# A change to a kernel

A Trainium2 kernel in raw Bass. Each change is traced through the code before it is run; then its result is given, and at the end why.

## The inputs

From the reference program:

~~~python
kernel_name = 'mk_gnn_ffn_d1_gnn_r8_481e9d'
~~~

The reference program's inputs, by name, type and shape:

~~~text
x: float32 [12500, 256]
src: int32 [200000]
dst: int32 [200000]
edge_weight: float32 [200000]
L0_gnn_W1: float32 [256, 256]
L0_gnn_b1: float32 [256]
L0_gnn_W2: float32 [256, 256]
L0_gnn_b2: float32 [256]
L0_ffn_W1: float32 [256, 1024]
L0_ffn_b1: float32 [1024]
L0_ffn_Wg: float32 [1024, 8]
L0_ffn_bg: float32 [8]
L0_ffn_Wd: float32 [8, 1024, 256]
L0_ffn_bd: float32 [8, 256]
~~~

## The kernel

This version passes the check below. Parts that the changes do not touch are left out, as marked.

~~~python
import concourse.bass as bass
from concourse import mybir
from contextlib import ExitStack
P = 128
def bass_gnn_then_routed_ffn(
    nc: bass.Bass,
    x: bass.AP,
    src: bass.AP,
    dst: bass.AP,
    edge_weight: bass.AP,
    gnn_W1: bass.AP,
    gnn_b1: bass.AP,
# ... lines 13 to 16 left out
    ffn_Wg: bass.AP,
    ffn_bg: bass.AP,
    ffn_Wd: bass.AP,
# ... lines 20 to 26 stand in the diff
    HID = ffn_W1.shape[1]
    NX = ffn_Wg.shape[1]
    KC = C // P
    KH = HID // P
    T = 4
    GE = T * P
    W = 96
    SLOTS = 8
    HALF = SLOTS // 2
    ITERS = -(-E // (GE * SLOTS))
    NG = ITERS * SLOTS
    NH = NG // HALF
    NB = -(-N // P)
    LAST = N - (NB - 1) * P
    NPAD = NB * P
    LEAD = 2
    DEPTH = 5
    AGG = NPAD + W
    GCH = -(-NG // P)
    TBL = NG + 8
    FULL_ROWS = E // GE
    LAST_EDGES = E - FULL_ROWS * GE
    BODY = (GCH - 1) * P
    TAILG = NG - BODY
    NT = NB + NX - 1
    QB = 4
    RING = 2 * QB
    LB = 7
    PAY = HID + C
    FAR = float(NT * P)
    PG = P + NX
    PERB = 512 // PG
    FUSED = 2 * PERB
# ... lines 60 to 76 stand in the diff
            return ctx.enter_context(nc.sbuf_tensor(name, shape, dt))
        def ps(name, shape):
            return ctx.enter_context(nc.psum_tensor(name, shape, f32))
        def sem(name):
            return ctx.enter_context(nc.semaphore(name))
        aggT = sb("aggT", [P, KC, AGG])
# ... lines 83 to 89 stand in the diff
        cur = sb("cur", [P, T])
        woff = sb("woff", [P, KWIN + 1])
        regs = sb("regs", [1, NH, 4], i32)
        wins = sb("wins", [1, NG, 2], i32)
        wg1 = sb("wg1", [P, KC, C])
        wg2 = sb("wg2", [P, KC, C])
        w1 = sb("w1", [P, KC, HID])
        identg = sb("identg", [P, KH, PG])
        b1col = sb("b1col", [P, KH])
        brow = sb("brow", [P, 2 * C + NX])
        zb = sb("zb", [P, C])
        ident = sb("ident", [P, P])
# ... lines 102 to 108 stand in the diff
        rstd = sb("rstd", [P, LNB, T])
        nmr = sb("nmr", [P, LNB, T])
        zeros = sb("zeros", [P, KC, P])
# ... lines 112 to 115 left out
        HT = work[:, 0:HID].rearrange("p (k n) -> p k n", k=KH)
        hid = work[:, HID:2 * HID].rearrange("p (k n) -> p k n", k=KH)
        payh = work[:, 2 * HID:3 * HID]
        w0 = 3 * HID
        xnT = work[:, w0:w0 + C].rearrange("p (k n) -> p k n", k=KC)
        xn2, x1, xb = (work[:, w0 + C * n:w0 + C * (n + 1)] for n in (1, 2, 3))
        hout = payh[:, 0:C]
        bstat = sb("bstat", [P, 6])
        bmv = sb("bmv", [P, 2])
        bstd = sb("bstd", [P, 2])
        lgpart = sb("lgpart", [P, 2, NX])
# ... lines 127 to 138 stand in the diff
            v = flat[:, n * RW:(n + 1) * RW]
            return (v if dt is f32 else v.bitcast(dt)).rearrange("p (c e) -> p c e", c=GCH)
        rdst_i, rsrc_i, rwgt, rdst, rsrc, rrel = table(0, i32), table(1, i32), table(2), table(3), table(4), table(5)
        def gvec(n, dt=f32):
            v = flat[:, 6 * RW + n * GCH:6 * RW + (n + 1) * GCH]
            return v if dt is f32 else v.bitcast(dt)
        def grow(n, dt=f32):
            v = work[0:1, n * GCH * P:(n + 1) * GCH * P]
# ... lines 147 to 157 left out
        payx = flat[:, o2 + QB * C:o2 + QB * C + QB * PAY].rearrange("p (b f) -> p b f", b=QB)
# ... lines 159 to 166 left out
        pA = ps("pA", [P, 2, 512])
# ... lines 168 to 171 left out
        pOV = pZ[:, C:C + KC * W]
        pROW = (pC[0:1, 0:NG], pC[0:1, 512:512 + NG], pT[0:1, 0:NG])
        pL = pT[:, 0:2 * NT]
        pF = pC[:, :].rearrange("p (b n) -> p b n", b=2)[:, :, 0:PERB * PG].rearrange("p b (c g) -> p b c g", g=PG)
        pLG = pA[:, 1, KC * W:KC * W + NX]
        block = ctx.enter_context(nc.Block())
# ... lines 178 to 184 stand in the diff
        s_tchain = sem("dve_table_step")
        s_float = sem("edge_rows_float")
        s_tT = sem("table_transposed")
# ... lines 188 to 192 left out
        s_xin = [sem(f"x_loaded_{i}") for i in range(SLOTS)]
        s_xst = [sem(f"xn_stored_{i}") for i in range(SLOTS)]
# ... lines 195 to 199 left out
        s_na = sem("normalised_by_act")
        s_np = sem("normalised_by_pool")
        s_aggclear = sem("aggT_cleared")
# ... lines 203 to 208 stand in the diff
        s_ovS = [sem(f"overflow_S_ready_{l}") for l in range(2)]
        s_ovmm = [sem(f"overflow_multiplied_{l}") for l in range(2)]
        s_ovadd = [sem(f"overflow_added_{l}") for l in range(2)]
        s_ovc = [sem(f"overflow_window_moved_{l}") for l in range(2)]
        s_stage = [sem(f"block_staged_{l}") for l in range(2)]
        s_z = [sem(f"Z_ready_{l}") for l in range(2)]
        s_zexp = [sem(f"Z_exp_ready_{l}") for l in range(2)]
# ... lines 216 to 222 stand in the diff
        s_xb = sem("x_block_loaded")
        s_tick = sem("dve_tick_step")
# ... lines 225 to 233 left out
        s_lgp = sem("logits_parts_ready")
        s_lg = sem("logits_copied")
# ... lines 236 to 242 stand in the diff
        s_oh = sem("choice_ready")
        s_rank = sem("ranks_ready")
# ... lines 245 to 260 left out
        def need(eng, semaphore, value):
            if isinstance(value, int) and value < 1:
                return
            eng.wait_ge(semaphore, value)
        def hold(eng, semaphore, value):
            if isinstance(value, int) and value < 1:
                return
            eng.wait_ge(semaphore, value)
            if not isinstance(value, int):
                eng.sem_inc(s_held[eng.engine], 1)
        class Steps:
            def __init__(self, eng, semaphore):
                self.eng, self.sem, self.base, self.n = eng, semaphore, 0, 0
            def then(self, ins, own=False):
                self.n += 1
                ins.then_inc(self.sem, 1)
                (hold if own else need)(self.eng, self.sem, self.base + self.n)
# ... lines 278 to 285 left out
        def block_of(j):
            return bass.ds(j * -P + (NB - 1) * P, P)
        def flows(k, j):
            return not isinstance(j, int) or j - k < NB
        def half_flags(eng, h):
            v = eng.value_load(regs[0:1, bass.ds(h, 1), 0], min_val=0, max_val=(1 << 17) - 1)
            return v >> 16, (v >> 8) & 255, v & 255
        def overflow_windows(eng, g):
            ws = eng.value_load(wins[0:1, bass.ds(g, 1), 0], min_val=0, max_val=NG * P)
            we = eng.value_load(wins[0:1, bass.ds(g, 1), 1], min_val=0, max_val=NG * P)
            return ws, we
        def ticks(eng, start, end, tick):
            with eng.If(start < end):
# ... lines 299 to 304 stand in the diff
                return x[bass.ds(c * (T * P), T * P), :].rearrange("(t p) f -> p t f", p=P)
            def xn_chunk(c):
                return xn_d[bass.ds(c * (T * P), T * P), :].rearrange("(t p) f -> p t f", p=P)
            AHEAD = SLOTS - 2
            for c in range(2):
                sp.dma_start(rows[:, c, :, :], x_chunk(c)).then_inc(s_xin[c], 16)
            sp.wait_ge(s_rows_clear, 3)
            for to, frm in ((rdst_i, dst), (rsrc_i, src), (rwgt, edge_weight)):
                sp.dma_start(to[:, 0:GCH - 1, :],
                             frm[0:BODY * GE].rearrange("(c p e) -> p c e", p=P, e=GE)).then_inc(s_rows, 16)
                sp.dma_start(to[0:FULL_ROWS - BODY, GCH - 1, :],
                             frm[BODY * GE:FULL_ROWS * GE].rearrange("(p e) -> p e", e=GE)).then_inc(s_rows, 16)
                sp.dma_start(to[FULL_ROWS - BODY:FULL_ROWS - BODY + 1, GCH - 1, 0:LAST_EDGES],
                             frm[FULL_ROWS * GE:E].rearrange("(a e) -> a e", a=1)).then_inc(s_rows, 16)
            for c in range(2, AHEAD):
                sp.dma_start(rows[:, c, :, :], x_chunk(c)).then_inc(s_xin[c], 16)
            for i in runs(sp, LNI):
                for s in range(SLOTS):
                    c = SLOTS * i + s
                    to = (s + AHEAD) % SLOTS
                    if not isinstance(i, int) or c + AHEAD <= LNC:
                        need(sp, s_xst[to], 16 * (i + 1 if s >= 2 else i))
                        if isinstance(i, int) and c + AHEAD == LNC:
                            sp.dma_start(rows[:, to, 0, :], x[LNC * T * P:(NB - 1) * P, :]).then_inc(s_xin[to], 16)
                            sp.dma_start(rows[0:LAST, to, 1, :], x[(NB - 1) * P:N, :]).then_inc(s_xin[to], 16)
                        else:
                            sp.dma_start(rows[:, to, :, :], x_chunk(c + AHEAD)).then_inc(s_xin[to], 16)
# ... lines 332 to 334 left out
                    sp.dma_start(xn_chunk(c), rows[:, s, :, :]).then_inc(s_xst[s], 16)
            sp.wait_ge(s_nd, LNC + 1)
            sp.wait_ge(s_na, LNC + 1)
            sp.dma_start(xn_d[LNC * T * P:(NB - 1) * P, :], rows[:, 0, 0, :]).then_inc(s_xst[0], 16)
            sp.dma_start(xn_d[(NB - 1) * P:N, :], rows[0:LAST, 0, 1, :]).then_inc(s_xst[0], 16)
            for to, frm in ((wg1, gnn_W1), (wg2, gnn_W2), (w1, ffn_W1),
                            (identg[:, :, P:PG], ffn_Wg)):
                sp.dma_start(to[:, :, :], frm.rearrange("(k p) n -> p k n", p=P)).then_inc(s_w, 16)
            for at, frm in ((0, gnn_b1), (C, gnn_b2), (2 * C, ffn_bg)):
                n = frm.shape[0]
                sp.dma_start(brow[:, at:at + n], frm.rearrange("(a n) -> a n", a=1).to_broadcast([P, n]))\
# ... lines 346 to 388 stand in the diff
                             ffn_Wd[:, k * P:(k + 1) * P, :].rearrange("x p c -> p x c")).then_inc(s_wd, 16)
            sp.dma_start(bd, ffn_bd.rearrange("x (a c) -> a (x c)", a=1).to_broadcast([P, NX * C])).then_inc(s_wd, 16)
            sp.wait_ge(s_out[0], 16 * (NT // QB + 1))
            for q in range(1, QB):
                sp.wait_ge(s_out[q], 16 * (NT // QB))
        @block.gpsimd
        def _(pool):
            pool.memset(rdst_i[0:TAILG, GCH - 1, :], N - 1).then_inc(s_rows_clear, 1)
            pool.memset(rsrc_i[0:TAILG, GCH - 1, :], 0).then_inc(s_rows_clear, 1)
            pool.memset(rwgt[0:TAILG, GCH - 1, :], 0.0).then_inc(s_rows_clear, 1)
            pool.memset(ones[:, :], 1.0).then_inc(s_const, 1)
            pool.wait_ge(s_const, 1)
            pool.affine_select(out=ident[:, :], in_=ones[:, :], compare_op=ALU.is_equal, fill=0.0, base=0,
                               pattern=[[-1, P]], channel_multiplier=1).then_inc(s_const, 1)
            pool.affine_select(out=flip[:, :], in_=ones[:, :], compare_op=ALU.is_equal, fill=0.0, base=-(P - 1),
                               pattern=[[1, P]], channel_multiplier=1).then_inc(s_const, 1)
            pool.affine_select(out=before[:, :], in_=ones[:, :], compare_op=ALU.is_gt, fill=0.0, base=0,
# ... lines 406 to 414 stand in the diff
            for i in runs(pool, LNI):
                for s in range(SLOTS):
                    c = SLOTS * i + s
                    hold(pool, s_nmr, c + 1)
# ... lines 419 to 437 stand in the diff
                                .then_inc(s_gath[layer][s], 16)
            for i in runs(pool, NB // (2 * LB)):
                for n in range(2):
                    c = 2 * i + n
                    hold(pool, s_lmm, c - 1)
                    hold(pool, s_in, c + 1)
# ... lines 444 to 451 stand in the diff
                                        bass.IndirectOffsetOnAxis(ids[:, r:r + 1], 0)).then_inc(s_pg[q], 16)
            def scatter(t, q, r):
                hold(pool, s_o, t + 3)
                pool.indirect_dma_start(out, bass.IndirectOffsetOnAxis(ids[:, r:r + 1], 0), obuf[:, q, :],
                                        None, bounds_check=N - 1, oob_is_err=False).then_inc(s_out[q], 16)
            for q in range(QB):
                gather(q, q, q)
            for i in runs(pool, NT // RING):
# ... lines 460 to 466 left out
        def _(act):
            def copy_table(n):
# ... lines 469 to 471 left out
                at = NG - c * P - cnt
# ... lines 473 to 475 left out
            def root(c, par, n):
                act.wait_ge(s_var, c + 1)
                act.activation(std[:, par, 0:n], mv[:, par, 0:n, 1], ACT.Sqrt, bias=epsc[:, :]).then_inc(s_std, 1)
            def normalise(c, slot, par, n):
                act.wait_ge(s_nmr, c + 1)
                for t in range(1, max(n - 1, 2)):
                    last = act.activation(rows[:, slot, t, :], rows[:, slot, t, :], ACT.Identity,
                                          bias=nmr[:, par, t:t + 1], scale=rstd[:, par, t:t + 1])
                last.then_inc(s_na, 1)
            for i in runs(act, LNI):
# ... lines 486 to 491 stand in the diff
                        normalise(c - 1, (s - 1) % SLOTS, (s - 1) % LNB, T)
            root(LNC, 0, LTAIL)
            normalise(LNC - 1, SLOTS - 1, LNB - 1, T)
            normalise(LNC, 0, 0, LTAIL)
            act.wait_ge(s_tcopied, 3 * GCH)
            act.wait_ge(s_const, NCONST)
            act.wait_ge(s_grow, 1)
            act.activation(aggT[:, 1, :], zeros[:, 0, 0:1].to_broadcast([P, AGG]), ACT.Copy).then_inc(s_aggclear, 1)
# ... lines 500 to 505 left out
            def exponent(layer, j):
                act.wait_ge(s_zb[layer], j + 2)
                act.wait_ge(s_elu[layer], j + 1)
# ... lines 509 to 511 left out
            def tick1(j, h):
                if flows(0, j):
                    stage_block(0, j, h)
                exponent(0, j)
# ... lines 516 to 521 stand in the diff
                if flows(1, j):
                    exponent(1, j)
                if flows(2, j):
                    act.wait_ge(s_var2, j + 1)
# ... lines 526 to 532 stand in the diff
                if flows(4, j):
# ... lines 534 to 547 stand in the diff
                tick2(j, None)
            act.wait_ge(s_dlog, 1)
# ... lines 550 to 561 left out
        def _(dve):
# ... lines 563 to 565 left out
            dve.wait_ge(s_const, 3)
            v.tensor_copy(identg[:, :, 0:P], ident[:, :].unsqueeze(1).to_broadcast([P, KH, P])).then_inc(s_const, 1)
            def tables():
                dve.wait_ge(s_rows, 9 * 16)
                parts = ((P, slice(0, GCH - 1)), (TAILG, slice(GCH - 1, GCH)))
                for n, c in parts:
                    v.tensor_copy(rsrc[0:n, c, :], rsrc_i[0:n, c, :]).then_inc(s_float, 1)
                    tc.then(v.tensor_copy(rdst[0:n, c, :], rdst_i[0:n, c, :]))
                LO, HI, D, Q = gvec(0), gvec(1), gvec(2), gvec(3)
                Di, Qi, NVi = gvec(5, i32), gvec(6, i32), gvec(7, i32)
                tc.then(v.memset(flat[:, 6 * RW:6 * RW + 2 * GCH], 0.0))
# ... lines 577 to 582 stand in the diff
                     .then_inc(s_float, 1)
                assert W == 96
# ... lines 585 to 593 left out
            def statistics(c, slot, par, n):
                for t in range(n):
                    last = v.bn_stats(stats[:, par, t, :], rows[:, slot, t, :])
                lnc.then(last, own=True)
                for t in range(n):
                    last = v.bn_aggr(mv[:, par, t, :], stats[:, par, t, :])
                last.then_inc(s_var, 1)
            def scales(c, slot, par, n):
                dve.wait_ge(s_std, c + 1)
                lnc.then(v.reciprocal(rstd[:, par, 0:n], std[:, par, 0:n]))
                v.scalar_tensor_tensor(out=nmr[:, par, 0:n], in0=mv[:, par, 0:n, 0], scalar=-1.0,
                                       in1=rstd[:, par, 0:n], op0=ALU.mult, op1=ALU.mult).then_inc(s_nmr, 1)
# ... lines 606 to 621 left out
            dve.wait_ge(s_xin[0], 16 * (LNI + 2))
            dve.wait_ge(s_na, LNC - (LNB - 1))
            dve.wait_ge(s_np, LNC - (LNB - 1))
            statistics(LNC, 0, 0, LTAIL)
            scales(LNC - 1, SLOTS - 1, LNB - 1, T)
            scales(LNC, 0, 0, LTAIL)
            def stage_idx(layer, h, half):
                v.tensor_copy(idx[:, half, :, :], tsrc[:, :, bass.ds(h * HALF, HALF)].rearrange("p t g -> p g t"))\
                 .then_inc(s_idx[layer], 1)
            dve.wait_ge(s_tcopied, 3 * GCH)
# ... lines 632 to 637 stand in the diff
            tc.then(v.tensor_copy(LOr[:, 0:NG], pROW[0]))
            tc.then(v.tensor_copy(HIr[:, 0:NG], pROW[1]))
            tc.then(v.tensor_copy(NVf[:, 0:NG], pROW[2]))
            tc.then(v.tensor_tensor_scan(INC[:, 0:NG], NVf[:, 0:NG], NVf[:, 0:NG], 0.0, ALU.add, ALU.bypass))
            tc.then(v.tensor_tensor(STA[:, 0:NG], INC[:, 0:NG], NVf[:, 0:NG], ALU.subtract))
            for r, frm in ((0, STA), (1, INC)):
                tc.then(v.tensor_copy(wins[0:1, :, r], frm[:, 0:NG]))
            LO4 = LOr[:, 0:NG].rearrange("o (h g) -> o h g", g=HALF)
# ... lines 646 to 675 left out
            for sm in (s_zb[0], s_zb[1], s_xn2, s_hb, s_elu[0], s_elu[1], s_var2, s_xTc, s_lg):
                dve.sem_inc(sm, 1)
            dve.sem_inc(s_o, 2)
            dve.wait_ge(s_const, NCONST)
            dve.wait_ge(s_tcopied, 3 * GCH)
# ... lines 681 to 683 left out
            def build_S(layer, g, half):
                dve.wait_ge(s_mm[layer], g + (SLOTS - 1))
                for t in range(T):
                    last = v.tensor_scalar(S[:, half, t, :], iota_w[:, :], tdst[:, t, bass.ds(g, 1)],
                                           twgt[:, t, bass.ds(g, 1)], ALU.is_equal, ALU.mult)
                last.then_inc(s_S[layer], 1)
            def overflow(layer, g, base):
                ws, we = overflow_windows(dve, g)
                with dve.If(ws < we):
                    with dve.Fori(ws, we) as w:
                        k = within(w - ws + 1, 1, KWIN)
                        v.tensor_scalar(cur[:, :], tdst[:, :, bass.ds(g, 1)].rearrange("p t g -> p (t g)"),
                                        woff[:, bass.ds(k, 1)], None, ALU.subtract).then_inc(s_ovc[layer], 1)
                        dve.wait_ge(s_ovc[layer], w + 1)
                        for t in range(T):
                            last = v.tensor_scalar(Sov[:, t, :], iota_w[:, :], cur[:, t:t + 1],
                                                   twgt[:, t, bass.ds(g, 1)], ALU.is_equal, ALU.mult)
                        last.then_inc(s_ovS[layer], 1)
                        dve.wait_ge(s_ovmm[layer], w + 1)
                        at = within(base + k * W, 0, N - 1)
# ... lines 704 to 707 left out
            def edges_half(layer, h, with_overflow):
                for u in range(HALF):
                    g = HALF * h + u
                    if u % 2 == 0:
                        pair = dve.value_load(regs[0:1, bass.ds(h, 1), 1 + u // 2], min_val=0,
                                              max_val=(1 << 2 * PACK) - 1)
                        bases = [nc.s_assert_within(one, 0, N - 1, skip_runtime_bounds_check_because=
                                                    "a dst is below the number of nodes")
                                 for one in (pair & ((1 << PACK) - 1), pair >> PACK)]
                    hold(dve, s_add[layer], g + 2)
                    if with_overflow:
                        overflow(layer, g, bases[u % 2])
                    dve.wait_ge(s_mm[layer], g + 1 + SLOTS)
                    to = aggT[:, :, bass.ds(bases[u % 2], W)]
                    v.tensor_tensor(to, to, pA[:, u % 2, 0:KC * W].rearrange("p (k n) -> p k n", k=KC), ALU.add)\
                     .then_inc(s_add[layer], 1)
                    build_S(layer, g + 2, u % 2)
            def z_biased(layer, j):
                dve.wait_ge(s_z[layer], j + 1)
                dve.wait_ge(s_zexp[layer], j + 1)
                dve.wait_ge(s_elu[layer], j + 1)
                v.tensor_tensor(zb[:, :], pZ[:, 0:C], brow[:, layer * C:(layer + 1) * C], ALU.add)\
                 .then_inc(s_zb[layer], 1)
            def elu(layer, j, to):
# ... lines 732 to 738 stand in the diff
            def tick1(j):
                z_biased(0, j)
                elu(0, j, hout).then_inc(s_elu[0], 1)
                if flows(0, j):
                    dve.wait_ge(s_blkclear, j + 1)
            bc = Steps(dve, s_tick)
            def tick2(j):
                bc.base, bc.n = 3 * j, 0
# ... lines 747 to 757 left out
                if flows(1, j):
                    bc.then(elu(1, j, zb[:, :]))
                if flows(2, j):
                    dve.wait_ge(s_std2, j + 2)
                    bc.then(v.reciprocal(bstd[:, 1:2], bstd[:, 0:1]))
                    dve.wait_ge(s_xT, j + 1)
# ... lines 764 to 770 stand in the diff
                    bc.then(v.bn_stats(bstat[:, :], x1), own=True)
                    v.bn_aggr(bmv[:, :], bstat[:, :]).then_inc(s_var2, 1)
                dve.wait_ge(s_payc, j + 2)
                hold(dve, s_log, j + 2)
# ... lines 775 to 778 left out
                v.tensor_tensor(LG[:, bass.ds(j * -1 + (NB - 1 + DEPTH), 1), :].rearrange("p b e -> p (b e)"), lgpart[:, 0, :],
                                lgpart[:, 1, :], ALU.add).then_inc(s_lg, 1)
            for layer in range(2):
                if layer:
# ... lines 783 to 789 stand in the diff
                for half in range(2):
                    build_S(layer, half, half)
                with dve.Fori(0, ITERS) as i:
                    for half in range(2):
                        h = 2 * i + half
                        ovf, start, end = half_flags(dve, h)
                        with dve.If(ovf > 0):
                            edges_half(layer, h, True)
# ... lines 798 to 806 left out
            dve.wait_ge(s_lg, NB + DEPTH + 1)
            dve.wait_ge(s_mm[1], NG + SLOTS)
            lg = LG[:, 0:NB, :]
            DL, EX, SC, OH, CNT, INC, PL = (gate(n) for n in range(7))
# ... lines 811 to 831 left out
            HB = NB // 2
# ... lines 833 to 835 left out
            for e in range(NX):
                last = v.tensor_tensor_scan(INC[:, :, e], CNT[:, :, e], CNT[:, :, e], 0.0, ALU.add, ALU.bypass)
            gc.then(last)
            gc.then(v.tensor_tensor(PL, INC, CNT, ALU.subtract))
            n_e, tiles, ends, starts, first = (zexp[:, 8 * n:8 * n + NX] for n in range(5))
# ... lines 841 to 850 left out
            for n in range(2):
                half = PL[:, n * HB:(n + 1) * HB, :]
# ... lines 853 to 898 left out
            def output(t, q):
                ec = dve.value_load(etab[0:1, bass.ds(t, 1)], min_val=0, max_val=(NX - 1) * C)
                dve.wait_ge(s_y, t + 3)
                v.tensor_tensor(obuf[:, q, :], pA[:, q % 2, 0:C], bd[:, bass.ds(ec, C)], ALU.add).then_inc(s_yb, 1)
                dve.wait_ge(s_yb, t + 1)
                v.scalar_tensor_tensor(out=obuf[:, q, :], in0=obuf[:, q, :], scalar=lists[:, 1, bass.ds(t, 1)],
                                       in1=payx[:, q, HID:PAY], op0=ALU.mult, op1=ALU.add).then_inc(s_o, 1)
# ... lines 906 to 914 left out
            dve.wait_ge(s_out[0], 16 * (NT // QB))
            output(NT - 1, 0)
        @block.tensor
        def _(pe):
            mm = nc.tensor.matmul
            for layer in range(2):
                pe.sem_inc(s_mm[layer], SLOTS)
            pe.wait_ge(s_const, 3)
            pe.wait_ge(s_gvec, 1)
            for c in range(GCH):
                cnt = P if c < GCH - 1 else TAILG
                at = NG - c * P - cnt
                for to, vector in zip(pROW, (gvec(0), gvec(1), gvec(3))):
                    last = mm(to[:, at:at + cnt], vector[0:cnt, c:c + 1], flip[0:cnt, P - cnt:P],
                              start=True, stop=True)
            last.then_inc(s_grow, 1)
            pe.wait_ge(s_float, 2 + GCH)
            pe.wait_ge(s_rows, 9 * 16)
            n = 0
            for rowtable in (rrel, rsrc, rwgt):
                for c in range(GCH):
                    cnt = P if c < GCH - 1 else TAILG
                    need(pe, s_tcopied, n - 1)
                    for t in range(T):
                        at = (n % 2) * 512 + t * P
                        last = mm(pB[:, at:at + cnt], rowtable[0:cnt, c, t * P:(t + 1) * P],
                                  flip[0:cnt, P - cnt:P], start=True, stop=True)
                    last.then_inc(s_tT, 1)
                    n += 1
            pe.wait_ge(s_tcopied, 3 * GCH)
            pe.wait_ge(s_regs, 1)
            pe.wait_ge(s_const, NCONST)
# ... lines 947 to 956 stand in the diff
                wg = (wg1, wg2)[layer]
                pe.wait_ge(s_stage[layer], j + 2)
                pe.wait_ge(s_zb[layer], j + 2)
                for k in range(KC):
                    last = mm(pZ[:, 0:C], stage[:, k, :], wg[:, k, :], start=(k == 0), stop=(k == KC - 1))
                last.then_inc(s_z[layer], 1)
            def tick1(j):
                z_part(0, j)
            def tick2(j):
                if flows(4, j - 1):
                    pe.wait_ge(s_gelu, j + 1)
                pe.wait_ge(s_payc, j + 1)
# ... lines 969 to 972 left out
                for m in range(FUSED, KH):
                    at = C + (m - FUSED) * P
                    last = nc.tensor.transpose(pT[:, at:at + P], HT[:, m, :], ident[:, :])
                last.then_inc(s_hback, 1)
                for m in range(FUSED, KH):
                    last = mm(pLG, HT[:, m, :], identg[:, m, P:PG], start=(m == FUSED), stop=(m == KH - 1))
                last.then_inc(s_log, 1)
                if flows(3, j):
                    pe.wait_ge(s_hb, j + 2)
                    for m in range(KH):
                        for k in range(KC):
                            last = mm(pB[:, m * P:(m + 1) * P], w1[:, k, m * P:(m + 1) * P], xnT[:, k, :],
                                      start=(k == 0), stop=(k == KC - 1))
                    last.then_inc(s_hT, 1)
                if flows(0, j):
                    z_part(1, j)
                if flows(2, j):
                    pe.wait_ge(s_xn2, j + 2)
                    pe.wait_ge(s_payc, j + 2)
                    for k in range(KC):
# ... lines 993 to 1022 stand in the diff
            pe.wait_ge(s_payc, NB + DEPTH + 1)
            pe.wait_ge(s_hb, NB + 5)
            HB = NB // 2
            for to, what in ((pB, before), (pC, ones)):
                for n in range(2):
                    last = mm(to[:, n * 512:n * 512 + HB * NX], what[:, :],
                              gate(3)[:, n * HB:(n + 1) * HB, :].rearrange("p b e -> p (b e)"), start=True, stop=True)
            last.then_inc(s_rank, 1)
            pe.wait_ge(s_xTc, NB + 3)
            for i in runs(pe, NB // (2 * LB)):
                for n in range(2):
                    pe.wait_ge(s_tile, 2 * i + n + 1)
                    pe.wait_ge(s_tgate, 2 * i + n + 1)
                    for k in range(LB):
                        outer = isinstance(i, int)
                        last = mm(pL, lane_is[:, n, k, :], tile_is[:, n, k, :, :].rearrange("p v n -> p (v n)"),
                                  start=(outer and i == 0 and n == 0 and k == 0),
                                  stop=(outer and i > 0 and n == 1 and k == LB - 1))
                    last.then_inc(s_lmm, 1)
            pe.wait_ge(s_wd, 16 * (KH + 1))
            pe.wait_ge(s_etr, 1)
            def transpose_tile(i, q):
                pe.wait_ge(s_pg[q], 16 * (i + 1))
                for m in range(KH):
                    last = nc.tensor.transpose((pB, pC)[q % 2][:, m * P:(m + 1) * P],
                                               payx[:, q, m * P:(m + 1) * P], ident[:, :])
                last.then_inc(s_eT, 1)
            def expert(t, q):
# ... lines 1051 to 1054 left out
                for m in range(KH):
                    last = mm(pA[:, q % 2, 0:C], HTx[:, q % 2, m, :], wdk[:, m, bass.ds(ec, C)],
                              start=(m == 0), stop=(m == KH - 1))
                last.then_inc(s_y, 1)
# ... lines 1059 to 1082 left out
~~~

## The check

Each version is built for the chip and then run in the instruction-level simulator with its race detector on. The run must end, and the outputs must be finite and agree with the reference within bounds. A version can fail by a data race, a semaphore race, a deadlock, NaN or inf, wrong values, a read of memory that it has not written, or a refusal by the build. The simulator fills memory that was never written with NaN and refuses most reads of bytes that still belong to an earlier tile.

## Change 1, to the kernel above

~~~diff
--- before.py
+++ after.py
@@ -20,7 +20,7 @@
     ffn_bd: bass.AP,
     out: bass.AP,
 ):
-    f32, i32 = mybir.dt.float32, mybir.dt.int32
+    f32, i32, i16, u8 = mybir.dt.float32, mybir.dt.int32, mybir.dt.int16, mybir.dt.uint8
     ALU, ACT, AX = mybir.AluOpType, mybir.ActivationFunctionType, mybir.AxisListType
     N, C = x.shape
     E = dst.shape[0]
@@ -60,17 +60,24 @@
     EPS = 1e-5
     PACK = 14
     KWIN = (N - 1) // W
+    XT = T - 1
+    XSP, XACT, XREGS = 88, 40, 32
+    XPAD = 2 * SLOTS
+    ROWB = 4 * C
     LNC = NB // T
     LNI = LNC // SLOTS
     LNB = 4
     LTAIL = NB - LNC * T
     assert NH - 1 + LEAD >= NB
+    assert N < (1 << 15) and XSP + XACT == P and FULL_ROWS >= NG - SLOTS and NG - SLOTS == BODY
     assert SLOTS == 2 * HALF and HALF == 4 and NB < 256 and NPAD < (1 << PACK)
     assert NB % (2 * LB) == 0 and C + (KH - FUSED) * P <= 512 and 0 < TAILG <= 32 and FULL_ROWS > BODY
     assert LNC == LNI * SLOTS and SLOTS % LNB == 0 and 3 * GCH <= LNC and LTAIL == 2 and NT % RING == 1 and NH < P
     xn_d = nc.dram_tensor("xn_scratch", [N, C], f32, kind="Internal").ap()
-    h1_d = nc.dram_tensor("h1_scratch", [NPAD, C], f32, kind="Internal").ap()
-    pay_d = nc.dram_tensor("pay_scratch", [NPAD, PAY], f32, kind="Internal").ap()
+    h1_d = nc.dram_tensor("h1_scratch", [NPAD + P, C], f32, kind="Internal").ap()
+    pay_d = nc.dram_tensor("pay_scratch", [NPAD + DEPTH * P, PAY], f32, kind="Internal").ap()
+    xp_d = nc.dram_tensor("x_padded", [NPAD, C], f32, kind="Internal").ap()
+    xoff_d = nc.dram_tensor("row_offsets", [XPAD + NG, P], i32, kind="Internal").ap()
     ctx = ExitStack()
     with ctx:
         def sb(name, shape, dt=f32):
@@ -83,7 +90,7 @@
         rows = sb("rows", [P, SLOTS, T, C])
         tdst = sb("tdst", [P, T, TBL])
         twgt = sb("twgt", [P, T, TBL])
-        tsrc = sb("tsrc", [P, T, TBL])
+        tsrc = sb("tsrc", [P, T, TBL], i16)
         idx = sb("idx", [P, 2, HALF, T], i32)
         S = sb("S", [P, 2, T, W])
         Sov = sb("Sov", [P, T, W])
@@ -102,7 +109,6 @@
         flip = sb("flip", [P, P])
         ones = sb("ones", [P, P])
         before = sb("before", [P, P])
-        iota_w = sb("iota_w", [P, W])
         stats = sb("stats", [P, LNB, T, 6])
         mv = sb("mv", [P, LNB, T, 2])
         std = sb("std", [P, LNB, T])
@@ -127,12 +133,14 @@
         LG = sb("LG", [P, NB + DEPTH, NX])
         epsc = sb("epsc", [P, 1])
         prefer = sb("prefer", [P, NX])
-        tnum = sb("tnum", [P, NT])
         iota_p = sb("iota_p", [P, P])
+        iota_w, tnum = iota_p[:, 0:W], iota_p[:, 0:NT]
         node = sb("node", [P, NB])
         lists = sb("lists", [P, 2, NT])
         ids = sb("ids", [P, RING], i32)
         etab = sb("etab", [1, NT], i32)
+        xrow = sb("xrow", [P, C])
+        xoff = [sb(f"xoff_{e}", [1, n], i32) for e, n in (("sp", XSP), ("act", XACT))]
         flat = aggT[:, :, :].rearrange("p k n -> p (k n)")
         RW = GCH * GE
         def table(n, dt=f32):
@@ -178,7 +186,7 @@
         s_held = {e.engine: sem(f"held_{n}") for n, e in
                   (("sync", nc.sync), ("pool", nc.gpsimd), ("dve", nc.vector), ("act", nc.scalar))}
         s_const = sem("constants_ready")
-        NCONST = 12
+        NCONST = 10
         s_rows_clear = sem("edge_rows_padded")
         s_rows = sem("edge_rows_loaded")
         s_w = sem("weights_loaded")
@@ -203,6 +211,11 @@
         s_blkclear = sem("aggT_block_cleared")
         s_idx = [sem(f"indices_staged_{l}") for l in range(2)]
         s_gath = [[sem(f"rows_gathered_{l}_{i}") for i in range(SLOTS)] for l in range(2)]
+        s_xoff = sem("row_offsets_ready")
+        s_xoffst = sem("row_offsets_stored")
+        s_xpad = sem("x_padded_stored")
+        s_ring = [[sem(f"row_offsets_loaded_{l}_{e}") for e in ("sp", "act")] for l in range(2)]
+        s_xrow = [[sem(f"single_rows_loaded_{l}_{e}") for e in ("sp", "act")] for l in range(2)]
         s_S = [sem(f"S_ready_{l}") for l in range(2)]
         s_mm = [sem(f"group_multiplied_{l}") for l in range(2)]
         s_add = [sem(f"group_added_{l}") for l in range(2)]
@@ -216,7 +229,6 @@
         s_zb = [sem(f"Z_biased_{l}") for l in range(2)]
         s_zneg = [sem(f"Z_negative_part_{l}") for l in range(2)]
         s_elu = [sem(f"elu_ready_{l}") for l in range(2)]
-        s_free = [sem(f"elu_store_done_{l}") for l in range(2)]
         s_eln = [sem(f"elu_step_{l}") for l in range(2)]
         s_h1st = sem("h1_stored")
         s_x1st = sem("x1_stored")
@@ -236,7 +248,6 @@
         s_hback = sem("hidden_transposed_back")
         s_payc = sem("hidden_rows_copied")
         s_payst = sem("hidden_rows_stored")
-        s_payfree = sem("hidden_rows_store_done")
         s_gate = sem("dve_gate_step")
         s_dlog = sem("logits_less_max_ready")
         s_gexp = sem("gate_exp_ready")
@@ -299,6 +310,49 @@
                 with eng.Fori(start, end) as j:
                     tick(nc.s_assert_within(j, 0, NB - 1, skip_runtime_bounds_check_because=
                                             "the table's last end is the number of blocks"))
+        def pairs(eng, body):
+            with eng.Fori(0, ITERS // 2) as q:
+                for par in range(2):
+                    body(2 * q + par, par)
+            body(ITERS - 1, (ITERS - 1) % 2)
+        def source_stored(eng, layer):
+            if layer == 0:
+                eng.wait_ge(s_xst[0], 16 * (LNI + 2))
+                for s in range(1, SLOTS):
+                    eng.wait_ge(s_xst[s], 16 * LNI)
+            else:
+                eng.wait_ge(s_h1st, 16 * (NB + 2))
+        def row_buffer(par):
+            return xrow[:, :] if par else rows[:, SLOTS - 1, XT, :]
+        def load_offsets(eng, layer, who, i):
+            n, lane = (XSP, XACT)[who], (0, XSP)[who]
+            row = i * -SLOTS + (XPAD + NG - SLOTS)
+            eng.dma_start(xoff[who][:, :], xoff_d[bass.ds(row, 1), lane:lane + n]).then_inc(s_ring[layer][who], 16)
+        def single_rows(eng, layer, who, i, par, first, last):
+            n, lane = (XSP, XACT)[who], (0, XSP)[who]
+            source = (xn_d, h1_d)[layer].rearrange("n c -> (n c)").bitcast(u8)
+            to = row_buffer(par).bitcast(u8)
+            for at in range(first, last, XREGS):
+                upto = min(at + XREGS, last)
+                if at == 0:
+                    hold(eng, s_mm[layer], SLOTS * i + 1)
+                    hold(eng, s_ring[layer][who], 16 * (i + 1))
+                _, values = nc.values_load_multi_w_load_instructions(
+                    xoff[who][0:1, at:upto], engines=[eng.engine], min_val=0, max_val=(N - 1) * ROWB,
+                    skip_runtime_bounds_check_because="a src is a node's number")
+                if at == 0:
+                    hold(eng, s_xrow[layer][who], 16 * (i * n + 1))
+                if upto == n:
+                    load_offsets(eng, layer, who, i + 1)
+                for k, v in enumerate(values, lane + at):
+                    eng.dma_start(to[k:k + 1, :], source[bass.ds(v, ROWB)].rearrange("(a n) -> a n", a=1))\
+                       .then_inc(s_xrow[layer][who], 16)
+        def start_rows(eng, layer, who):
+            eng.sem_inc(s_xrow[layer][who], 16)
+            if layer:
+                eng.wait_ge(s_ring[0][who], 16 * (ITERS + 1))
+            load_offsets(eng, layer, who, 0)
+            source_stored(eng, layer)
         @block.sync
         def _(sp):
             def x_chunk(c):
@@ -346,43 +400,12 @@
                   .then_inc(s_w, 16)
             with nc.allow_non_contiguous_dma(reason="1024 bias values, once"):
                 sp.dma_start(b1col[:, :], ffn_b1.rearrange("(k p) -> p k", p=P)).then_inc(s_w, 16)
-            sp.sem_inc(s_free[0], 1)
-            sp.wait_ge(s_elu[0], 2)
-            sp.sem_inc(s_free[0], 1)
-            with sp.Fori(0, NB) as b:
-                sp.wait_ge(s_elu[0], b + 3)
-                sp.dma_start(h1_d[block_of(b), :], hout).then_inc(s_h1st, 16)
-                sp.wait_ge(s_h1st, 16 * (b + 1))
-                sp.sem_inc(s_free[0], 1)
-            sp.sem_inc(s_free[1], 1)
-            sp.sem_inc(s_payfree, 1)
-            sp.wait_ge(s_elu[1], 1)
-            def load_x(j):
-                if isinstance(j, int) and j == 0:
-                    sp.dma_start(xb[0:LAST, :], x[(NB - 1) * P:N, :]).then_inc(s_xb, 16)
-                else:
-                    sp.dma_start(xb, x[block_of(j), :]).then_inc(s_xb, 16)
-            load_x(0)
-            def blocks_io(j, load=None, x1_rows=True, hidden_rows=True):
-                if x1_rows or load is not None:
-                    sp.wait_ge(s_elu[1], j + 2)
-                if load is not None:
-                    load()
-                if x1_rows:
-                    sp.dma_start(pay_d[block_of(j - 1), HID:PAY], x1).then_inc(s_x1st, 16)
-                    sp.wait_ge(s_x1st, 16 * j)
-                sp.sem_inc(s_free[1], 1)
-                sp.wait_ge(s_payc, j + 2)
-                if hidden_rows:
-                    sp.dma_start(pay_d[block_of(j - DEPTH), 0:HID], payh).then_inc(s_payst, 16)
-                    sp.wait_ge(s_payst, 16 * (j - DEPTH + 1))
-                sp.sem_inc(s_payfree, 1)
-            for j in range(DEPTH):
-                blocks_io(j, lambda: load_x(j), x1_rows=j > 0, hidden_rows=False)
-            with sp.Fori(DEPTH, NB) as j:
-                blocks_io(j, lambda: load_x(j))
-            for j in range(NB, NB + DEPTH):
-                blocks_io(j, x1_rows=j == NB)
+            sp.dma_start(xp_d[0:N, :], x[:, :]).then_inc(s_xpad, 16)
+            sp.dma_start(xp_d[N:NPAD, :], x[0:NPAD - N, :]).then_inc(s_xpad, 16)
+            sp.wait_ge(s_xoffst, 3 * 16)
+            for layer in range(2):
+                start_rows(sp, layer, 0)
+                pairs(sp, lambda i, par: single_rows(sp, layer, 0, i, par, 0, XSP))
             sp.wait_ge(s_stage[1], NB + 1)
             for k in range(KH):
                 sp.dma_start(wdk[:, k, :].rearrange("p (x c) -> p x c", x=NX),
@@ -406,9 +429,9 @@
                                pattern=[[1, P]], channel_multiplier=-1).then_inc(s_const, 1)
             for t in (tdst, twgt, tsrc):
                 pool.memset(t[:, :, NG:TBL], 0.0).then_inc(s_tbl_clear, 1)
-            for to, pattern, base, per_lane in ((iota_w, [[1, W]], 0, 0), (woff, [[W, KWIN + 1]], 0, 0),
+            for to, pattern, base, per_lane in ((woff, [[W, KWIN + 1]], 0, 0),
                                                 (prefer, [[-1, NX]], NX, 0), (iota_p, [[1, P]], 0, 0),
-                                                (tnum, [[1, NT]], 0, 0), (node, [[P, NB]], 0, 1)):
+                                                (node, [[P, NB]], 0, 1)):
                 pool.iota(to[:, :], pattern, base=base, channel_multiplier=per_lane,
                           allow_small_or_imprecise_dtypes=True).then_inc(s_const, 1)
             pool.memset(zeros[:, :, :], 0.0).then_inc(s_const, 1)
@@ -419,19 +442,14 @@
                     pool.tensor_scalar(rows[:, s, T - 1, :], rows[:, s, T - 1, :], mv[:, s % LNB, T - 1, 0:1],
                                        rstd[:, s % LNB, T - 1:T], ALU.subtract, ALU.mult).then_inc(s_np, 1)
             for layer, source in ((0, xn_d), (1, h1_d)):
-                if layer == 0:
-                    pool.wait_ge(s_xst[0], 16 * (LNI + 2))
-                    for s in range(1, SLOTS):
-                        pool.wait_ge(s_xst[s], 16 * LNI)
-                else:
-                    pool.wait_ge(s_h1st, 16 * NB)
+                source_stored(pool, layer)
                 with pool.Fori(0, ITERS) as i:
                     for s in range(SLOTS):
                         g = SLOTS * i + s
                         if s % HALF == 0:
                             hold(pool, s_idx[layer], 2 * i + s // HALF + 1)
                         hold(pool, s_mm[layer], g + 1)
-                        for t in range(T):
+                        for t in range(XT if s == SLOTS - 1 else T):
                             at = idx[:, s // HALF, s % HALF, t:t + 1]
                             pool.indirect_dma_start(rows[:, s, t, :], None, source,
                                                     bass.IndirectOffsetOnAxis(at, 0))\
@@ -444,8 +462,8 @@
                     pool.tensor_tensor(tile_is[:, n, :, 1, :], in_tile[:, n, :, :],
                                        per_node(4)[:, bass.ds(c * LB, LB)].unsqueeze(2).to_broadcast([P, LB, NT]),
                                        ALU.mult).then_inc(s_tgate, 1)
-            pool.wait_ge(s_payst, 16 * NB)
-            pool.wait_ge(s_x1st, 16 * NB)
+            pool.wait_ge(s_payst, 16 * (NB + DEPTH + 1))
+            pool.wait_ge(s_x1st, 16 * (NB + 2))
             def gather(t, q, r):
                 hold(pool, s_ids, t + 1)
                 pool.indirect_dma_start(payx[:, q, :], None, pay_d,
@@ -486,6 +504,14 @@
                 for s in range(SLOTS):
                     c = SLOTS * i + s
                     root(c, s % LNB, T)
+                    if isinstance(c, int) and c == LNC - SLOTS:
+                        act.wait_ge(s_xoff, 2)
+                        act.dma_start(xoff_d[XPAD:XPAD + BODY, :].rearrange("(c p) e -> p c e", p=P),
+                                      rsrc_i[:, 0:GCH - 1, XT * P:T * P]).then_inc(s_xoffst, 16)
+                        act.dma_start(xoff_d[XPAD + BODY:XPAD + NG, :],
+                                      rsrc_i[0:TAILG, GCH - 1, XT * P:T * P]).then_inc(s_xoffst, 16)
+                        act.wait_ge(s_const, NCONST)
+                        act.dma_start(xoff_d[0:XPAD, :].bitcast(f32), zeros[0:XPAD, 0, :]).then_inc(s_xoffst, 16)
                     if isinstance(c, int) and c >= LNC - 3 * GCH:
                         copy_table(c - (LNC - 3 * GCH))
                     if not (isinstance(c, int) and c == 0):
@@ -516,6 +542,8 @@
                 if flows(0, j):
                     hold(act, s_stage[0], j + 2)
                     act.activation(aggT[:, :, block_of(j)], zeros[:, :, :], ACT.Copy).then_inc(s_blkclear, 1)
+                act.wait_ge(s_elu[0], j + 2)
+                act.dma_start(h1_d[block_of(j - 1), :], hout).then_inc(s_h1st, 16)
             def tick2(j, h):
                 if flows(0, j):
                     stage_block(1, j, h)
@@ -526,7 +554,7 @@
                     act.wait_ge(s_xn2, j + 1)
                     act.activation(bstd[:, 0:1], bmv[:, 1:2], ACT.Sqrt, bias=epsc[:, :]).then_inc(s_std2, 1)
                 act.wait_ge(s_hback, j + 2)
-                act.wait_ge(s_payfree, j + 1)
+                act.wait_ge(s_payst, 16 * (j + 1))
                 act.activation(payh[:, 0:FUSED * P].rearrange("p (b c n) -> p b c n", b=2, n=P), pF[:, :, :, 0:P],
                                ACT.Copy)
                 act.activation(payh[:, FUSED * P:], pT[:, C:C + (KH - FUSED) * P], ACT.Copy).then_inc(s_payc, 1)
@@ -534,14 +562,32 @@
                     act.wait_ge(s_hb, j + 2)
                     act.wait_ge(s_log, j + 2)
                     act.activation(HT, hid, ACT.Gelu).then_inc(s_gelu, 1)
+                act.wait_ge(s_payc, j + 2)
+                act.dma_start(pay_d[block_of(j - DEPTH), 0:HID], payh).then_inc(s_payst, 16)
+                if flows(1, j):
+                    act.wait_ge(s_elu[1], j + 2)
+                    act.dma_start(pay_d[block_of(j - 1), HID:PAY], x1).then_inc(s_x1st, 16)
+                if flows(0, j):
+                    act.dma_start(xb, xp_d[block_of(j), :]).then_inc(s_xb, 16)
             for sm in (s_stage[0], s_zexp[0], s_stage[1], s_zexp[1], s_std2, s_gelu, s_payc):
                 act.sem_inc(sm, 1)
+            for sm in (s_h1st, s_x1st, s_payst):
+                act.sem_inc(sm, 16)
+            def iteration(layer, i, par):
+                for half in range(2):
+                    if not isinstance(i, int):
+                        single_rows(act, layer, 1, i + 1, 1 - par, half * XACT // 2, (half + 1) * XACT // 2)
+                    h = 2 * i + half
+                    _, start, end = half_flags(act, h)
+                    ticks(act, start, end, lambda j: (tick1, tick2)[layer](j, h))
+            act.wait_ge(s_xoffst, 3 * 16)
+            act.wait_ge(s_xpad, 2 * 16)
             for layer in range(2):
-                with act.Fori(0, ITERS) as i:
-                    for half in range(2):
-                        h = 2 * i + half
-                        _, start, end = half_flags(act, h)
-                        ticks(act, start, end, lambda j: (tick1, tick2)[layer](j, h))
+                start_rows(act, layer, 1)
+                if layer:
+                    act.dma_start(xb, xp_d[block_of(0), :]).then_inc(s_xb, 16)
+                single_rows(act, layer, 1, 0, 0, 0, XACT)
+                pairs(act, lambda i, par: iteration(layer, i, par))
                 if layer == 0:
                     tick1(NB, None)
             for j in range(NB, NB + DEPTH):
@@ -577,6 +623,9 @@
                 for n, c in parts:
                     v.tensor_reduce(LO[0:n, c], rdst[0:n, c, :], axis=AX.X, op=ALU.min)
                     tc.then(v.tensor_reduce(HI[0:n, c], rdst[0:n, c, :], axis=AX.X, op=ALU.max))
+                for n, c in parts:
+                    mine = rsrc_i[0:n, c, XT * P:T * P]
+                    v.tensor_scalar(mine, mine, ROWB.bit_length() - 1, None, ALU.logical_shift_left).then_inc(s_xoff, 1)
                 for c in range(GCH):
                     n = P if c < GCH - 1 else TAILG
                     v.tensor_scalar(rrel[0:n, c, :], rdst[0:n, c, :], LO[0:n, c:c + 1], None, ALU.subtract)\
@@ -632,6 +681,7 @@
             for half in range(2):
                 stage_idx(0, half, half)
             dve.wait_ge(s_grow, 1)
+            dve.wait_ge(s_xoffst, 3 * 16)
             v.memset(aggT[:, 0, :], 0.0).then_inc(s_aggclear, 1)
             dve.wait_ge(s_grow, 1)
             LOr, HIr, NVf, INC, STA = grow(1, i32), grow(0), grow(2), grow(3), grow(4)
@@ -732,7 +782,7 @@
                 dve.wait_ge(s_zexp[layer], j + 2)
                 v.tensor_scalar(zexp[:, :], zexp[:, :], -1.0, None, ALU.add).then_inc(s_eln[layer], 1)
                 if layer == 0:
-                    dve.wait_ge(s_free[0], j + 1)
+                    dve.wait_ge(s_h1st, 16 * (j + 1))
                 dve.wait_ge(s_eln[layer], j + 1)
                 return v.scalar_tensor_tensor(out=to, in0=zb[:, :], scalar=0.0, in1=zexp[:, :],
                                               op0=ALU.max, op1=ALU.add)
@@ -764,7 +814,7 @@
                     v.tensor_scalar(xn2, x1, bmv[:, 0:1], bstd[:, 1:2], ALU.subtract, ALU.mult).then_inc(s_xn2, 1)
                 if flows(1, j):
                     dve.wait_ge(s_xb, 16 * (j + 1))
-                    dve.wait_ge(s_free[1], j + 1)
+                    dve.wait_ge(s_x1st, 16 * (j + 1))
                     dve.wait_ge(s_xn2, j + 2)
                     v.tensor_tensor(x1, zb[:, :], xb, ALU.add).then_inc(s_elu[1], 1)
                     dve.wait_ge(s_elu[1], j + 2)
@@ -783,7 +833,7 @@
                     dve.wait_ge(s_blkclear, NB)
                     dve.wait_ge(s_w, 8 * 16)
                     for s in range(SLOTS):
-                        dve.wait_ge(s_gath[0][s], 16 * T * ITERS)
+                        dve.wait_ge(s_gath[0][s], 16 * (T if s < SLOTS - 1 else XT) * ITERS)
                     for half in range(2):
                         stage_idx(layer, half, half)
                 dve.sem_inc(s_add[layer], 2)
@@ -947,10 +997,11 @@
             for sm in (s_xT, s_hT, s_z[0], s_z[1], s_log, s_hback):
                 pe.sem_inc(sm, 1)
             pe.sem_inc(s_y, 2)
-            def products(slot, Sx, to, semaphore):
+            def products(slot, par, Sx, to, semaphore):
                 for k in range(KC):
                     for t in range(T):
-                        last = mm(to[:, k * W:(k + 1) * W], rows[:, slot, t, k * P:(k + 1) * P], Sx[:, t, :],
+                        edge = row_buffer(par) if slot == SLOTS - 1 and t == XT else rows[:, slot, t, :]
+                        last = mm(to[:, k * W:(k + 1) * W], edge[:, k * P:(k + 1) * P], Sx[:, t, :],
                                   start=(t == 0), stop=(t == T - 1))
                 last.then_inc(semaphore, 1)
             def z_part(layer, j):
@@ -993,30 +1044,36 @@
                         last = nc.tensor.transpose(pT[:, k * P:(k + 1) * P], xn2[:, k * P:(k + 1) * P], ident[:, :])
                     last.then_inc(s_xT, 1)
                 pe.wait_ge(s_lg, j + 2)
-            def edges_half(layer, i, h, half, with_overflow):
+            def edges_half(layer, i, par, h, half, with_overflow):
                 for u in range(HALF):
                     s, g = half * HALF + u, HALF * h + u
-                    pe.wait_ge(s_gath[layer][s], 16 * T * (i + 1))
+                    if s == SLOTS - 1:
+                        pe.wait_ge(s_gath[layer][s], 16 * XT * (i + 1))
+                        for who, n in enumerate((XSP, XACT)):
+                            pe.wait_ge(s_xrow[layer][who], 16 * (i * n + n + 1))
+                    else:
+                        pe.wait_ge(s_gath[layer][s], 16 * T * (i + 1))
                     if with_overflow:
                         ws, we = overflow_windows(pe, g)
                         with pe.If(ws < we):
                             with pe.Fori(ws, we) as w:
                                 pe.wait_ge(s_ovS[layer], w + 1)
-                                products(s, Sov, pOV, s_ovmm[layer])
+                                products(s, par, Sov, pOV, s_ovmm[layer])
                     pe.wait_ge(s_S[layer], g + 1)
                     pe.wait_ge(s_add[layer], g + 1)
-                    products(s, S[:, s % 2, :, :], pA[:, s % 2, :], s_mm[layer])
+                    products(s, par, S[:, s % 2, :, :], pA[:, s % 2, :], s_mm[layer])
             pe.wait_ge(s_w, 8 * 16)
+            def iteration(layer, i, par):
+                for half in range(2):
+                    h = 2 * i + half
+                    ovf, start, end = half_flags(pe, h)
+                    with pe.If(ovf > 0):
+                        edges_half(layer, i, par, h, half, True)
+                    with pe.Else():
+                        edges_half(layer, i, par, h, half, False)
+                    ticks(pe, start, end, (tick1, tick2)[layer])
             for layer in range(2):
-                with pe.Fori(0, ITERS) as i:
-                    for half in range(2):
-                        h = 2 * i + half
-                        ovf, start, end = half_flags(pe, h)
-                        with pe.If(ovf > 0):
-                            edges_half(layer, i, h, half, True)
-                        with pe.Else():
-                            edges_half(layer, i, h, half, False)
-                        ticks(pe, start, end, (tick1, tick2)[layer])
+                pairs(pe, lambda i, par: iteration(layer, i, par))
             for j in range(NB, NB + DEPTH):
                 tick2(j)
             pe.wait_ge(s_oh, 1)
~~~

### Trace

1. Hunks in order.
- dtypes `i16`, `u8` added.
- Constants `XT = 3`, `XSP, XACT, XREGS = 88, 40, 32`, `XPAD = 16`, `ROWB = 4*C`; new assert; `h1_d` grows by P rows, `pay_d` by DEPTH*P; new DRAM `xp_d`, `xoff_d`.
- `tsrc` becomes i16; `iota_w`, `tnum` become views of `iota_p`; new SBUF `xrow`, `xoff`; `NCONST` 12 to 10.
- New semaphores `s_xoff`, `s_xoffst`, `s_xpad`, `s_ring`, `s_xrow`; `s_free`, `s_payfree` removed.
- Helpers `pairs`, `source_stored`, `row_buffer`, `load_offsets`, `single_rows`, `start_rows`.
- SP: block stores and x loads removed; `xp_d` filled; single-row loads added.
- Pool: two iotas dropped; slot 7 gathers 3 tiles; final waits recounted.
- ACT: stores `xoff_d`, `h1_d`, `pay_d`, loads `xb`, issues single rows.
- DVE: shifts `rsrc_i` in place; waits move to `s_xoffst`, `s_h1st`, `s_x1st`, `s_gath`.
- PE: `products` reads `row_buffer(par)`; waits on `s_xrow`; loop through `pairs`.

2. Shapes. The assert `NG - SLOTS == BODY` gives TAILG = 8 and BODY a multiple of 128, so ITERS = BODY/8 + 1 is odd. `pairs` runs ITERS-1 trips in the loop and the last with par 0, covering all. `NH < P` gives NG < 512. `GCH - 1` must be at least 1 for the table loads. LTAIL = 2 and LNC a multiple of 8 with NB a multiple of 14 give NB = 98 as the smallest case. `NH - 1 + LEAD >= NB` then forces NG = 392, GCH = 4, ITERS = 49. KC = 2 (aggT planes 0 and 1), so C = 256, ROWB = 1024, and the shift is 10. (N-1)*1024 is below 2^24, and node numbers fit i16.

3. `s_const`. Two iota increments go, and NCONST falls by two. `iota_p[:, 0:96]` and `iota_p[:, 0:NT]` hold the same pattern `[[1, n]]`; NT = 98 + NX - 1 with NT % 8 == 1 fits in 128 for NX = 8. DVE waits `s_const >= NCONST` before `build_S`. Consistent.

4. In-place shift of `rsrc_i`. Does it overtake the copy `tensor_copy(rsrc, rsrc_i)`? Each copy is followed by `tc.then(...)` on the next DVE instruction, with a DVE wait, and three more waited steps follow. The Trainium skill ("PSUM — Partial Sum Buffer") states the VectorE queue is strict FIFO, so the read is retired. ACT reads after `s_xoff >= 2`, both increments. PE reads only the float `rsrc`.

5. Overwrite of the table area. `rsrc_i` is `flat[RW:2RW]` with RW = 2048; AGG = 12640, so it lies in plane 0. DVE clears plane 0 after the new `wait_ge(s_xoffst, 48)`; ACT clears only plane 1. The three `xoff_d` DMAs cover rows 0..15, 16..399, 400..407, and every waiter wants the full 48. Tail rows of `rsrc_i` were set to 0 by Pool. The wait `s_const >= NCONST` covers `zeros`.

6. Which row does `load_offsets` read? `flip` reverses the groups: table position g holds original group NG-1-g. Slot 7 of trip i is g = 8i+7, original group NG-8-8i. The row is `XPAD + NG - 8 - 8i`: 400 at i = 0, 16 at i = 48, 8 at i = 49, a zeroed pad row. Lane k is edge `XT*P + k`, partition k of tile 3. The mapping agrees.

7. `xoff` and `s_ring`. Load n brings the count to 16(n+1); trip i holds `16*(i+1)`. The next load is issued in the chunk with `upto == n`, after that chunk's register loads. On SP the chunks are 0-32, 32-64, 64-88; on ACT 0-20, 20-40. One load is in flight per semaphore. SP makes 49 trips, so 50 loads; ACT makes the prologue plus 48, also 50. Layer 1 waits `16*(ITERS+1)` = 800 on `s_ring[0]` before rewriting. The builder's ordering of a register load against a later DMA from the same engine is not printed, and the Trainium skill does not say; the loads are sequencer reads placed ahead of the DMA issue.

8. `s_xrow`. It starts at 16. Trip i holds `16*(i*n+1)`, all rows of earlier trips, before issuing. PE waits `16*((i+1)*n+1)`. Can rows of trip i+1 fill that count? They are issued only after the issuer has itself seen the same value, so no. SP's final value is 16*(49*88+1) = 69008, above 65535; the Trainium skill does not say how wide a semaphore is, so this stays open.

9. Row buffer reuse. Trip i writes the buffer last read in trip i-2, group 8i-9, whose product brings `s_mm` to 8+8i-8 = 8i. The hold on `8i+1` covers it; at i = 0 the preset 8 passes. On ACT, `single_rows(i+1)` needs group 8i done, which needs rows of trip i-1 only, issued a trip earlier, and ticks of trip i-1, already run by ACT: no cycle. Layer 1 trip 0 writes `rows[:, 7, 3]`, read by layer 0's group 391. `s_mm[1] >= 1` passes at once, but `source_stored` waits for `s_h1st >= 16*(NB+2)`. That includes the store of `tick1(NB)`, which follows the `z_part` of tick NB-1, run by PE in program order; the placement of the ticks before `tick1(NB)` comes from unprinted tables. PE's `tick1(NB)` appears only if printed elsewhere, so the chain is followed in step 10.

10. Last tick of layer 0. ACT calls `tick1(NB, None)`, whose `exponent` waits `s_zb[0] >= NB+2`. The PE lines show no `tick1(NB)` before or after the change. DVE's `z_biased(0, NB)` waits `s_z >= NB+1`, met by preset 1 plus NB products. The last block staged is block 0, and the final groups carry the lowest destinations, so `stage_block` of j = NB-1 should follow group 391's add. Its waits stand in left-out lines. Pool's layer-1 gathers into `rows` hang on the same store.

11. `s_h1st`. Preset 16; tick j waits `s_elu[0] >= j+2` and stores to `block_of(j-1)`, block NB at j = 0, inside the added P rows. DVE's elu j waits `16*(j+1)`, the store of j-1. Total 16*(NB+2). The old loop stored after `s_elu >= b+3` into block b, the same pairing. One store is in flight at a time.

12. `s_payst`, `s_x1st`, `s_xb`. `payh` copy j waits `16*(j+1)`; the store follows `s_payc >= j+2`; totals NB+DEPTH+1. Ticks 0..4 store to blocks NB+4..NB, in the padding. `x1` is stored for j = 0..NB, total NB+2. `xb` load in tick j follows `s_elu[1] >= j+2`, DVE's read of `xb`; DVE tick j waits for j+1 loads, as before. `hout` aliases `payh`; `start_rows(act, 1)` waits all h1 stores first. `xp_d` is fully written, waited at 32. Can ACT's new wait on `s_elu[1]` cycle? DVE's increment needs `s_zexp`, `s_std2` and the earlier load and store, all issued earlier on ACT; PE's `s_z` needs `s_payc` and `s_gelu` of earlier points. No cycle.

13. Removed SP waits. The `wdk` load keeps `s_stage[1] >= NB+1`, and SP now also passes the layer-1 row loop first.

14. Weighing. No printed line yields a certain fault. The open points are the 69008 count, register room for 32 loaded values, and SBUF space, where i16 `tsrc` and two dropped tiles offset `xrow`. The riskiest new access is the single-row DMA into `row_buffer(par)`, closed by `hold(eng, s_mm[layer], SLOTS * i + 1)` and PE's `s_xrow` wait. The forecast is a pass.

Verdict before the run: it passes the check (chance of passing: 57 in 100).

### Result

The version failed with a semaphore race.

~~~text
SemaphoreRace: The program ends on core 0 but no engine of the core is ordered after these semaphore increments. Wait for each on core 0 before the program ends (a plain Pool drain also waits for Pool's own DMAs):
  semaphore $164 row_offsets_loaded_1_sp: SP (I-1956) (incremented it to 800)
  semaphore $165 row_offsets_loaded_1_act: Activation (I-4467) (incremented it to 800)
~~~

## Trying a fix

The message names two increments that nothing is ordered after: the one that brings `row_offsets_loaded_1_sp` to 800, by SP, and the one that brings `row_offsets_loaded_1_act` to 800, by Activation. `start_rows` issues load 0, and `single_rows` for trip i issues load i + 1. With ITERS = 49 that makes 50 loads, and 16 * 50 = 800. The hold of the last trip, i = 48, asks for only 16 * 49 = 784. Layer 0's last load is awaited by `eng.wait_ge(s_ring[0][who], 16 * (ITERS + 1))`; layer 1 has no successor to do so. The change's unconditional `load_offsets(eng, layer, who, i + 1)` sets this off. Each issuer must wait for 800 once. Waits after the layer loops suffice and leave the uniform loop body alone, whereas skipping the load would also alter layer 0's count.

~~~diff
--- before.py
+++ after.py
@@ -407,4 +407,5 @@
                 start_rows(sp, layer, 0)
                 pairs(sp, lambda i, par: single_rows(sp, layer, 0, i, par, 0, XSP))
+            sp.wait_ge(s_ring[1][0], 16 * (ITERS + 1))
             sp.wait_ge(s_stage[1], NB + 1)
             for k in range(KH):
@@ -593,4 +594,5 @@
             for j in range(NB, NB + DEPTH):
                 tick2(j, None)
+            act.wait_ge(s_ring[1][1], 16 * (ITERS + 1))
             act.wait_ge(s_dlog, 1)
             act.activation(gate(1), gate(0), ACT.Exp).then_inc(s_gexp, 1)
~~~

Both issuers now wait for 800, which covers their last offset load. Each wait comes after the load has been issued and depends only on that DMA, so it cannot deadlock. No buffer or semaphore is added. The final row loads are awaited by PE, the final `s_x1st` and `s_payst` stores by Pool, and the final `s_xb` load by DVE. The message lists no other semaphore. The remaining risk is a value error that the race report hid. Chance of passing: 88 in 100.

The patched version passed the check.

The run confirms that the two added waits, each for 800, close the race and that it hid no further failure; the patched version was not run on a chip. It cures the fault and keeps the change whole. Neither hunk ran alone. The surplus load still runs, and SP and ACT each wait for it. "Each issuer must wait for 800 once" is too strong: a wait on any engine of the core would do. That skipping the load "would also alter layer 0's count" holds only for a skip in both layers; skipping the surplus load in layer 1 alone would leave that count as it is.

## Why change 1 failed

The rule comes from the message: before the program ends, some engine of the core must be ordered after every DMA's semaphore increment. Before the change neither these loads nor their semaphores existed, so nothing there needed a last wait.

Nothing reads `xoff` after layer 1's 50th load, so the code shows no harm to the output. What is missing is only the order between that DMA's completion and the end of the program.

The trace in hindsight. Step 7 had every number and stopped one line short. It counted "SP makes 49 trips, so 50 loads; ACT makes the prologue plus 48, also 50" and noted "Layer 1 waits `16*(ITERS+1)` = 800 on `s_ring[0]` before rewriting." It treated that wait as a guard on the rewriting of `xoff` and never asked who waits for 800 on `s_ring[1]`.

Step 6 had already noted that the load at i = 49 reads a zeroed pad row, which no trip uses. Step 14's "No printed line yields a certain fault" is therefore false.

Step 7's chunks "on ACT 0-20, 20-40" are those of the loop alone. The prologue call `single_rows(act, layer, 1, 0, 0, 0, XACT)` has 0-32 and 32-40, which leaves the load count as it is.

To carry over. When a change adds a loop that prefetches trip i+1 by DMA, compare each new semaphore's final value with its highest wait, separately for every layer and engine. Where no later pass supplies a wait, either the surplus last load is left out or some engine of the core must be ordered after its increment before the program ends. The same holds for any other DMA's semaphore increment, prefetch or not.
